# A change to a kernel

A Trainium2 kernel in Tile. Each change is traced through the code before it is run; then its result is given, and at the end why.

## The inputs

The reference program's inputs, by name, type and shape:

~~~text
x: float32 [16, 1024, 256]
adj: int32 [16, 1024, 1024]
L0_gnn_W: float32 [256, 256]
L0_gnn_a: float32 [4, 128]
L1_gnn_W: float32 [256, 256]
L1_gnn_a_src: float32 [4, 64]
L1_gnn_a_dst: float32 [4, 64]
L2_gnn_W: float32 [4, 256, 64]
L2_gnn_a_src: float32 [4, 5, 64]
L2_gnn_a_dst: float32 [4, 5, 64]
L2_gnn_bias: float32 [4, 64]
L2_gnn_ln_gamma: float32 [4, 64]
L2_gnn_ln_beta: float32 [4, 64]
L3_gnn_W: float32 [256, 256]
L3_gnn_a: float32 [1, 512]
~~~

## The kernel

This version passes the check below. Parts that the changes do not touch are left out, as marked.

~~~python
import math
from contextlib import ExitStack
import concourse.bass as bass
import concourse.tile as tile
from concourse import mybir
from concourse.masks import make_identity
from concourse._compat import with_exitstack
F32 = mybir.dt.float32
BF16 = mybir.dt.bfloat16
I32 = mybir.dt.int32
I16 = mybir.dt.int16
FP8 = mybir.dt.float8e4
# ... lines 13 to 16 left out
AX = mybir.AxisListType
P = 128
# ... lines 19 to 40 left out
):
    nc = tc.nc
    B, N, F = x.shape
    H, T, HO = a_src_2.shape
    NB = N // P
    KC = F // P
    HALF = 512
    NH = N // HALF
    SLOPE = (0.2, 0.2, 0.01, 0.2)
    HEADS = (H, H, H, 1)
    NSRC = (H, H, T * H, 1)
    VW = F + T * H
    const = ctx.enter_context(tc.tile_pool(name="const", bufs=1))
    state = ctx.enter_context(tc.tile_pool(name="state", bufs=1))
    work = ctx.enter_context(tc.tile_pool(name="work", bufs=3))
    small = ctx.enter_context(tc.tile_pool(name="small", bufs=4))
    ps_t = ctx.enter_context(tc.tile_pool(name="ps_t", bufs=2, space=bass.MemoryType.PSUM))
    ps_o = ctx.enter_context(tc.tile_pool(name="ps_o", bufs=2, space=bass.MemoryType.PSUM))
    ps_m = ctx.enter_context(tc.tile_pool(name="ps_m", bufs=2, space=bass.MemoryType.PSUM))
    ident = const.tile([P, P], F32, name="ident")
# ... lines 61 to 67 left out
    def rows(src: bass.AP, offset: int, dims: list, name: str, pool, **kw):
        t = pool.tile([P] + [n for _, n in dims], F32, name=name, **kw)
        nc.sync.dma_start(t, bass.AP(tensor=src.tensor, offset=src.offset + offset, ap=[[0, P]] + dims))
        return t
    wa, wd = [], []
    for layer in range(4):
        wa.append(const.tile([P, KC, F + NSRC[layer]], F32, name=f"wa{layer}"))
        wd.append(const.tile([P, KC, NSRC[layer]], F32, name=f"wd{layer}"))
# ... lines 76 to 82 left out
    with tc.tile_pool(name="prep", bufs=3) as prep:
        w3_in = prep.tile([P, KC, F], F32, name="w3_in")
        nc.sync.dma_start(w3_in, w_3.rearrange("(c p) f -> p c f", p=P))
        for k in range(KC):
            pw = ps_m.tile([P, HALF], F32, name="pm")
# ... lines 88 to 90 left out
        def fold(layer: int, row: bass.AP, to: bass.AP, n: int, k: int):
            prod = prep.tile([P, F], F32, name="prod")
            nc.vector.tensor_mul(prod, wa[layer][:, k, :F], row)
            nc.vector.tensor_reduce(to, prod.rearrange("p (h d) -> p h d", h=n), AX.X, ALU.add)
        for side in range(2):
# ... lines 96 to 98 left out
            for k in range(KC):
                for layer, r, n in ((0, r0, H), (1, r1, H), (3, r3, 1)):
                    to = wd[layer][:, k, :] if side else wa[layer][:, k, F:]
                    fold(layer, r if n == 1 else r.rearrange("p h d -> p (h d)"), to, n, k)
            for t in range(T):
                r2 = rows((a_src_2, a_dst_2)[side], t * HO, [[T * HO, H], [1, HO]], f"a2_{side}_{t}", prep, tag="r2")
                for k in range(KC):
                    to = wd[2][:, k, t * H : (t + 1) * H] if side else wa[2][:, k, F + t * H : F + (t + 1) * H]
# ... lines 107 to 149 left out
    def over_rows(layer: int, col: int, to: bass.AP):
        for s in range(NH):
            pb = ps_m.tile([P, HALF], F32, name="pm")
# ... lines 153 to 161 left out
    def attend(layer: int, logits: list, mx: bass.AP, src, po: bass.AP, heads: list, sums: bass.AP):
# ... lines 163 to 165 left out
        src = zeros[:, :n] if src is None else src
# ... lines 167 to 186 left out
    def attention(layer: int, pool, finish):
# ... lines 188 to 192 left out
        for nb in range(NB):
# ... lines 194 to 202 left out
            sums = small.tile([P, H], F32, name="sums")
# ... lines 204 to 212 left out
    def attention_by_type(pool, finish):
        v = v_all[0]
        for h in range(H):
# ... lines 216 to 218 left out
            for nb in range(NB):
# ... lines 220 to 235 left out
                sums = small.tile([P, H], F32, name="sums")
                attend(2, [lt], mx[:, 0:1], None, po, [h], sums)
                inv = small.tile([P, H], F32, name="inv")
                nc.vector.reciprocal(inv[:, 0:1], sums[:, 0:1])
                d = slice(h * HO, (h + 1) * HO)
# ... lines 241 to 249 left out
    def finish_2(nb: int):
        by_head = lambda ap: ap.rearrange("p (h d) -> p h d", h=H)
        wide = lambda ap: ap.unsqueeze(2).to_broadcast([P, H, HO])
# ... lines 253 to 255 left out
        s = small.tile([P, 4, H], F32, name="s")
        nc.vector.tensor_reduce(s[:, 0, :], by_head(o), AX.X, ALU.add)
        nc.vector.tensor_scalar_mul(s[:, 0, :], s[:, 0, :], 1.0 / HO)
# ... lines 259 to 261 left out
        nc.vector.tensor_reduce(s[:, 1, :], by_head(sq), AX.X, ALU.add)
        nc.vector.tensor_scalar(s[:, 2, :], s[:, 1, :], 1.0 / HO, 1e-6, ALU.mult, ALU.add)
# ... lines 264 to 269 left out
    def graph(b, nxt):
        worst = small.tile([P, 1], F32, name="worst")
        nc.vector.tensor_reduce(worst, off01, AX.X, ALU.max)
        pf = ps_m.tile([P, HALF], F32, name="pm")
        nc.tensor.transpose(pf[0:1, :P], worst, ident)
        far_max = small.tile([1, 1], F32, name="far_max")
        nc.vector.tensor_reduce(far_max, pf[0:1, :P], AX.X, ALU.max)
        typed = small.tile([1, 1], I32, name="typed")
        nc.vector.tensor_scalar(typed, far_max, 0.25 * N + 1.0, None, ALU.is_gt)
# ... lines 279 to 283 left out
        with tc.tile_pool(name="l0", bufs=1) as pool:
            attention(0, pool, finish_0)
        if nxt is not None:
            load_x(nxt)
        with tc.tile_pool(name="l1", bufs=1) as pool:
            attention(1, pool, finish_1)
        with tc.If(has_types > 0) as cmp:
            with tc.tile_pool(name="l2t", bufs=1) as pool:
                attention_by_type(pool, finish_2)
        with cmp.Else():
            with tc.tile_pool(name="l2", bufs=1) as pool:
                attention(2, pool, finish_2)
        for nb in range(NB):
            mask(nb, ALU.is_le)
        if nxt is not None:
# ... lines 299 to 303 left out
        with tc.tile_pool(name="l3", bufs=1) as pool:
# ... lines 305 to 310 left out
LEAST = 2.0**-40
LIVE = 4
# ... lines 313 to 318 left out
FETCH = 15000.0
APART = 5000.0
X_APART = 2000.0
LANDS = 8000.0
BY_DVE = 2
ROW_LEAD = 3
STAGGER = 4
V_ONES = 2
STORE = 2000.0
HOLD = 100
DIRECT = 3
FOLD = 25000.0
DELAY = 12000.0
EARLY = 100
EARLY_EDGES = 110
LOADED = 8
ROWS = 1
ATTS = 3
YS = 2
MANY = 4
PACE = 0.0
AHEAD = 52
TURNS = 2
# ... lines 342 to 348 left out
MARGIN = {"PE": M_PE, "ACT": M_ACT, "DVE": M_DVE}
# ... lines 350 to 353 left out
ORDER = (
# ... lines 355 to 361 left out
LATER = 30
LAST = 0
SPREAD = 0
SOONER = 300.0
AT_ONCE = -(10**6)
ACT_STATS = (0,)
SETTLE = 83.0
SECOND = 4000.0
APART_1 = 2000.0
BLOCK = 5000.0
LOOK = 25000.0
WARM = 66
WARM_MAX = 4
# ... lines 375 to 381 stand in the diff
        self.free = dict.fromkeys(("PE", "ACT", "DVE", "POOL", "SP"), 0.0)
        self.now = 0.0
        self.mode = None
        self.last = None
        self.made = {}
    def spend(self, engine: str, busy: float, more: float = 0.0, reads=(), writes=()):
        start = self.free[engine] if engine == self.last else max(self.free[engine], self.now)
        start = max(start, *(self.made.get(name, 0.0) for name in reads), 0.0)
        self.last = engine
        self.free[engine] = start + busy
        self.now = start + busy + more
        for name in writes:
            self.made[name] = self.now
    def cost(self, engine: str, op: str, a: tuple, k: dict):
        size = lambda ap: math.prod(ap.shape[1:])
        aps = [v for v in (*a, *k.values()) if hasattr(v, "shape")]
        n = max(size(v) for v in aps)
        if engine == "PE":
# ... lines 400 to 408 left out
        if op == "dma_start":
            total = math.prod(a[0].shape) * mybir.dt.size(a[0].dtype)
            return (600.0 if engine == "POOL" else 400.0), 2200.0 + total / 180.0
        given = sum(size(v) == 1 for v in aps)
        if engine == "ACT":
            if "accum_out" in k:
                return 328.0 + 0.833 * n + 92.0 * (given - 1), ACT_LATE + 30.0
            if n == 1024:
                return 1000.0, ACT_LATE
            if n <= 64:
                return 100.0 + 0.7 * n + (0.0, 50.0, 187.0)[min(given, 2)], ACT_LATE
            return 50.0 + 0.833 * n + 114.0 * given + (40.0 if given == 2 else 0.0), ACT_LATE
        if engine == "DVE":
# ... lines 422 to 425 left out
            if op == "scalar_tensor_tensor" and n == 512 and not given:
                return 716.0, DVE_LATE
            if op == "scalar_tensor_tensor" and n > 64 or n > 64:
                return 73.0 + 1.042 * n + 52.0 * given, DVE_LATE
# ... lines 430 to 437 left out
    def engine(self, eng, name: str):
        plan = self
        class Timed:
            def __getattr__(self, op):
                call = getattr(eng, op)
                def timed(*a, **k):
                    r = call(*a, **k)
                    aps = [v.tensor.name for v in (*a, *k.values()) if hasattr(v, "shape")]
                    own = [n for n in aps if not n.startswith(LARGE)]
                    plan.spend(name, *plan.cost(name, op, a, k), own[aps[0] in own :], own[: aps[0] in own])
# ... lines 448 to 451 left out
def kernel_body(ctx: ExitStack, tc: tile.TileContext, *args: bass.AP):
    nc = tc.nc
    keep = ctx.enter_context(tc.tile_pool(name="keep", bufs=1))
    wrong = keep.tile([1, 1], I32, name="wrong")
    fast_path(tc, keep, wrong, *args)
    again = nc.values_load(wrong[0:1, 0:1], min_val=0, max_val=1)
# ... lines 458 to 460 left out
def fast_path(
# ... lines 462 to 464 left out
    wrong: bass.AP,
    x: bass.AP,
    adj: bass.AP,
    w_0: bass.AP,
    a_0: bass.AP,
# ... lines 470 to 481 left out
):
    nc = tc.nc
    ctx.enter_context(tc.manual_schedule())
    plan = Plan()
    pe, act, dve, pool, sp = (
        plan.engine(e, name)
        for e, name in (
            (nc.tensor, "PE"),
# ... lines 490 to 492 left out
            (nc.sync, "SP"),
        )
    )
    G, N, F = x.shape
    H, T, HO = a_src_2.shape
    NB = N // P
    KC = F // P
    QUAD = 4
    NQ2 = NB // 2
    SLOPE = (0.2, 0.2, 0.01, 0.2)
    HEADS = (H, H, H, 1)
    LAYERS = len(HEADS)
    WIDTH = [F // n + 2 for n in HEADS]
    VW = max(n * w for n, w in zip(HEADS, WIDTH))
    MAXN = max(HEADS)
    const = ctx.enter_context(tc.tile_pool(name="const", bufs=1))
    ident = const.tile([P, P], F32, name="ident")
    make_identity(nc, ident)
# ... lines 511 to 518 left out
    greatest = const.tile([P, G * LAYERS], F32, name="greatest")
    sums = const.tile([P, G * NB], F32, name="sums")
    def rows(src: bass.AP, offset: int, dims: list):
        return bass.AP(tensor=src.tensor, offset=src.offset + offset, ap=[[0, P]] + dims)
    wa = [const.tile([P, KC, HEADS[i], WIDTH[i]], F32, name=f"wa{i}") for i in range(LAYERS)]
# ... lines 524 to 527 left out
    work = ctx.enter_context(tc.tile_pool(name="work", bufs=2))
    small = ctx.enter_context(tc.tile_pool(name="small", bufs=4))
# ... lines 530 to 534 left out
    def keep_warm(count: int):
        for _ in range(count):
            nc.tensor.transpose(scratch[:, :P], ident, ident)
    keep_warm(WARM)
    class Graph:
        pass
    class Unit:
        pass
    banks = [0.0] * BANKS
    spare = []
    def free_banks():
        if not spare and at_tile[0] == len(tiles) and not covered and opened and all(opened):
            spare.append(0)
            banks.extend(opened[-2:])
        mine = [k for k in range(BANKS) if banks[k] is not None]
        if spare and banks[BANKS + spare[0] % 2] is not None:
            mine.append(BANKS + spare[0] % 2)
        return mine
    def free_bank():
        mine = free_banks()
        return max(1.0, min(banks[k] for k in mine)) if mine else False
    def bank():
        k = min(free_banks(), key=lambda k: banks[k])
        banks[k] = None
        if k >= BANKS:
            spare[0] += 1
            return ps_o.tile([P, 512], F32, name="po"), k
        return ps_p.tile([P, 512], F32, name=f"pp{k}"), k
    def drop(k: int):
        banks[k] = plan.now
    def free_for(u: "Unit"):
        return free_bank() or (u is main[0] and free_wide())
    def bank_for(u: "Unit"):
        if free_bank() and (u is not main[0] or not free_wide() or free_bank() <= free_wide()):
            t, k = bank()
            return t, lambda: drop(k)
        t, k = wide_bank()
        return t[:, :512], lambda: leave_wide(k)
    wide_free = [0.0, 0.0]
    def free_wide():
        return max(1.0, min((t for t in wide_free if t is not None), default=0.0)) if any(t is not None for t in wide_free) else False
    def wide_bank(dt=F32):
        k = wide_free.index(min(t for t in wide_free if t is not None))
        wide_free[k] = None
        return ps_r.tile([P, 4096 // mybir.dt.size(dt)], dt, name=f"r{k}"), k
    def leave_wide(k: int):
# ... lines 581 to 634 stand in the diff
        yield "SP", lambda: (g.b < LIVE or layers[g.b - LIVE][0].g.done) and (
            g.b == 0
            or g.b == 1
            and layers[0][0].g.here
# ... lines 639 to 644 stand in the diff
        for k in range(pieces):
            c, q = k * 2 // pieces, k % (pieces // 2)
            some = slice(q * NB // pieces, (q + 1) * NB // pieces)
            of = x[g.b].rearrange("(q p c) f -> c p q f", p=P, c=2)[c][:, some]
            if k and g.b > 1:
                apart = plan.free["SP"] + X_APART
                yield "SP", lambda: apart
            sp.dma_start(g.x[:, c * NQ2 + some.start : c * NQ2 + some.stop, :], of)
        g.here = plan.now
    def load_edges(g: "Graph"):
        old = layers[g.b - LIVE][-1] if g.b >= LIVE else None
        yield "POOL", lambda: (
# ... lines 657 to 663 stand in the diff
        if g.b:
            near = dram.tile([N, N // 2], BF16, name="near", bufs=2)
            to = near.bitcast(FP8)
# ... lines 667 to 675 stand in the diff
                g.at.append(plan.now + 1000.0)
            g.loaded = g.at[0]
            add(g.until + 2 * STEPS, looked_over(g), g.at[-1] + LOOK)
            add(g.until + 2 * STEPS, settled(g), g.at[-1] + LOOK)
            return
        pieces = pieces_of(g)
        for k in range(0, N, N // pieces):
            yield "POOL", lambda: g.cast
            pool.dma_start(to[k : k + N // pieces, :], adj[g.b, k : k + N // pieces, :])
            g.cast = plan.free["POOL"] + (APART if g.b > 1 else APART_1)
        there = plan.now + (FETCH if g.b <= 1 else LANDS)
        for q in range(NQ2):
            yield "SP", lambda: there
            sp.dma_start(g.edges[:, q, :], near[:, q * P : (q + 1) * P], transpose=True)
        g.loaded = plan.now + 3000.0
        g.at = [g.loaded] * NQ2
        add(g.until + 2 * STEPS, looked_over(g), plan.now)
        add(g.until + 2 * STEPS, settled(g), plan.now)
    def settled(g: "Graph"):
        yield "POOL", lambda: max(g.loaded, 1.0)
        nc.gpsimd.drain()
        plan.spend("POOL", SETTLE * pieces_of(g))
    def pieces_of(g: "Graph"):
        return NB if g.b > 1 else 4
    def looked_over(g: "Graph"):
        e = g.edges.bitcast(FP8)
        for k in range(2 * NQ2):
            yield "ACT", lambda: max(g.loaded, 1.0)
            seen = work.tile([P, N], FP8, name="seen", bufs=1)
            at = g.b * NB + k
            of = e[:, k // 2, (k % 2) * N : (k % 2 + 1) * N]
            act.activation(seen, of, AF.Square, bias=-0.5, accum_out=sums[:, at : at + 1], saturate=False)
        g.checked = True
    def mask(g: "Graph", j: int):
        e = g.edges[:, j % NQ2, :].bitcast(FP8)
        return e.rearrange("p (n r c) -> p r n c", r=2, c=2)[:, :, :, j // NQ2]
# ... lines 712 to 714 left out
    def free_for_all(u: "Unit", count: int):
        if count == 1:
            return free_for(u)
        mine = sorted(banks[k] for k in free_banks())
        return len(mine) >= count and max(1.0, mine[count - 1])
    def normal(es: list, rs: bass.AP):
        u = es[0].u
        for e in es:
            e.hn = []
            for i in range(2):
                at = nb = 2 * e.pair + i
                e.hn.append(work.tile([P, F], F32, name="hn", bufs=2 * TURNS))
                (dve if i and (u is main[0] or either()[1] == "DVE") else pool).tensor_scalar(
                    e.hn[-1], u.g.x[:, nb, :], rs[:, 0, at : at + 1], rs[:, 2, at : at + 1], ALU.add, ALU.mult
                )
# ... lines 730 to 736 stand in the diff
        for e in es:
            ph, e.leave = bank_for(u)
            e.ph = ph.rearrange("p (k i n) -> p k i n", k=KC, i=2)
            for i in range(2):
                for k in range(KC):
                    pe.transpose(e.ph[:, k, i, :], e.hn[i][:, k * P : (k + 1) * P], ident)
            e.turned = plan.now
        for e in es:
            yield "ACT", None, AT_ONCE
            e.hT = work.tile([P, KC, 2 * P], F32, name="hT", bufs=PAIRS)
            act.activation(e.hT, e.ph.rearrange("p k i n -> p k (i n)"), AF.Relu)
            e.leave()
            for i in range(2):
                add(u.until, project(e, i), plan.now)
# ... lines 751 to 757 stand in the diff
                at = i * P + c
                pe.matmul(
                    pv[c : c + P // 2, :width],
                    e.hT[:, k, at : at + P // 2],
                    wa[u.layer][:, k, :, :].rearrange("p h e -> p (h e)"),
                    start=(k == 0),
                    stop=(k == KC - 1),
                )
        e.left -= 1
        e.read = plan.now
        yield "ACT", None, AT_ONCE
        act.copy(u.v[:, 2 * e.pair + i, :width], pv[:, :width])
        left()
        u.left -= 1
        u.there = plan.now
# ... lines 773 to 784 left out
    def prepare(u: "Unit"):
        n, w, layer = u.n, u.w, u.layer
        slope = SLOPE[layer]
        width = n * (w + 2)
        by_act = layer in ACT_STATS and u.g.b >= BY_ACT and (layer < 3 or u.g.b < G - 2)
        yield "ACT" if by_act else "DVE", lambda: (
            (u.held is None or u.held.v_done)
            and u.g.here
            and (u.past is None or len(u.past.finished) == u.past.n)
            and max(u.g.here, *(u.past.finished.values() if u.past else (0.0,)))
        )
        if n > 1 or u.g.b >= G - 2:
# ... lines 797 to 800 left out
        plan.now = max(plan.now, u.g.here)
        xt = u.g.x
        st = small.tile([P, NB, 2, 3], F32, name="st", bufs=2)
        rs = small.tile([P, 3, NB], F32, name="rs", bufs=4)
        if by_act:
            for i in range(2 * NB):
                if i == NB:
                    yield "POOL", None
# ... lines 809 to 811 left out
                seen = work.tile([P, N], FP8, name="seen", bufs=1)[:, : 2 * F].bitcast(BF16)
# ... lines 813 to 818 left out
                    act.activation(seen, xt[:, b, :], AF.Identity, accum_out=st[:, b, 0, 0:1])
            yield "POOL", None
            pool.tensor_scalar(rs[:, 1, :], st[:, :, 1, 0], 1.0 / F, 1e-5, ALU.mult, ALU.add)
            pool.tensor_tensor(rs[:, 2, :], rs[:, 1, :], neg_half, ALU.pow)
        else:
            for i in range(NB):
                if i:
                    yield "DVE", None
                dve.bn_stats(st[:, i].rearrange("p c s -> p (c s)"), xt[:, i, :])
# ... lines 828 to 833 stand in the diff
                all(e.turned for e in pairs[-TURNS : len(pairs) - TURNS + count])
                and max([1.0] + [e.turned for e in pairs[-TURNS : len(pairs) - TURNS + count]])
            )
            es = []
            for k in range(count):
                e = Unit()
                e.u, e.pair, e.turned, e.left, e.at = u, pair + k, False, 2, len(pairs)
                pairs.append(e)
                es.append(e)
            g = normal(es, rs)
            add(u.until, g, 0.0, next(g))
        yield "DVE", lambda: not u.left and u.there
# ... lines 846 to 853 left out
        dve.tensor_reduce(mx, v[:, :, :, w : w + 2].rearrange("p b h c -> p c h b"), AX.X, ALU.max)
        if u is main[0]:
            keep_warm(WARM_MAX)
        yield "PE", free_bank
        pm, k = bank()
        turned(pm, mine[:, 1, :])
        yield "DVE", None, AT_ONCE
        top = small.tile([P, 1], F32, name="top", bufs=3)
        dve.tensor_reduce(top, pm[:, : P // 2], AX.X, ALU.max)
        drop(k)
        yield "ACT", None
        act.activation(
            diag[:, : 4 * n].rearrange("p (f c) -> p f c", f=2),
            ident.rearrange("p (f c) -> p f c", f=2)[:, :, : 2 * n],
# ... lines 868 to 870 left out
        yield "PE", free_bank, u.until
        if u is main[0]:
            keep_warm(WARM_TOP)
        pa, k = bank()
        for half in range(0, P, P // 2):
            pe.matmul(pa[half : half + P // 2, : 4 * n], ones, diag[:, : 4 * n])
        yield "DVE", None, AT_ONCE
        c = small.tile([P, 4, MAXN], F32, name="c", bufs=2)
        S, D, U, L = (c[:, i, :n] for i in range(4))
        dve.tensor_reduce(c[:, 0:2, :n], pa[:, : 4 * n].rearrange("p (f c h) -> p c h f", f=2, c=2), AX.X, ALU.max)
        drop(k)
        wide = lambda ap: ap.unsqueeze(2).to_broadcast([P, n, NB])
        arg = small.tile([P, 5, MAXN, NB], F32, name="arg", bufs=2)[:, :, :n, :]
        eng, name = (dve, "DVE") if u is main[0] else either()
        yield name, None, u.until
        eng.tensor_sub(arg[:, 0], s, wide(S))
        u.fac = small.tile([P, 2, n, NB], F32, name=f"fac{n}", bufs=3)
        def others():
            eng, name = (dve, "DVE") if u is main[0] else either()
# ... lines 890 to 902 left out
            yield "POOL", None
            add(u.until, flatten(u, v), plan.now)
        add(u.until, others(), plan.now)
        yield "ACT", None, u.until
        near_end = mine[:, 0, : n * NB].rearrange("p (h b) -> p h b", h=n)
        act.activation(near_end, arg[:, 0], AF.Exp, scale=1.0 - slope)
        u.inv = small.tile([P, n, NB], F32, name=f"inv{n}", bufs=3)
        direct = u is main[0] or n == 1 and u.g.b >= G - DIRECT
        if direct:
            emptied = lambda: n > 1 or u.before is None or len(u.before.ps) == u.before.many * NB
# ... lines 913 to 925 stand in the diff
                add(u.until + LATE, last_layer(u), plan.now)
                return
            else:
                yield "DVE", None, AT_ONCE
                over = units.tile([P, N], F32, name="rows_one", bufs=1)
                dve.tensor_copy(over, pr)
                leave_wide(k)
                u.row.append((over, plan.now))
                add(u.until + LATE, last_layer(u), plan.now)
                return
        yield "PE", free_bank, u.until
        pr, k = bank()
        turned(pr, mine[:, 0, :])
        yield "DVE", None, AT_ONCE
        row = small.tile([P, P // 2], F32, name="row", bufs=1)
        dve.tensor_copy(row, pr[:, : P // 2])
        drop(k)
        yield "SP", None, u.until
        line = dram.tile([MAXN * NB, P], F32, name="line")
        for half in range(0, P, P // 2):
            sp.dma_start(line[: n * NB, half : half + P // 2], row[half : half + n * NB])
        flat = line[: n * NB]
        for h in range(len(u.row), n):
            yield "SP", lambda: (u.before is None or len(u.before.ps) == u.before.many * NB) if n == 1 else taken(ROWS, 4 * u.turn + h)
            if n > 1:
                over = units.tile([P, N], F32, name="rows", bufs=ROWS)
            else:
                over = units.tile([P, N], F32, name="rows_one", bufs=1)
            sp.dma_start(over, bass.AP(tensor=flat.tensor, offset=flat.offset + h * N, ap=[[0, P], [1, N]]))
            u.row.append((over, plan.now))
        if n == 1:
            add(u.until + LATE, last_layer(u), plan.now)
    def turned(to, of):
        for half in range(0, P, P // 2):
            pe.matmul(to[half : half + P // 2, : P // 2], of, ident[:, half : half + P // 2])
    def taken(count: int, k: int):
        k -= count
        return k < 0 or main[k // H].weighed > k % H
    def with_bias(u: "Unit", v: bass.AP):
        yield "POOL", lambda: not flats or (flats[-1].gathered == 2 * H and flats[-1].last)
        flats.append(u)
        u.vals = units.tile([P, NB, VW], F32, name="v_flat", bufs=1)
        to = u.vals.rearrange("p b (h e) -> p b h e", h=u.n)
        bias = bias_r.rearrange("p (h e) -> p h e", h=u.n)
        for b in range(0, NB, 2):
            if b:
                yield "POOL", None
            pool.tensor_add(
                to[:, b : b + 2, :, : u.w],
                v[:, b : b + 2, :, : u.w],
                bias.unsqueeze(1).to_broadcast([P, 2, u.n, u.w]),
            )
        u.biased = plan.now
    def flatten(u: "Unit", v: bass.AP):
        to = v
        if u.layer == 2:
            yield "POOL", lambda: hasattr(u, "biased") and u.biased
            to = u.vals.rearrange("p b (h e) -> p b h e", h=u.n)
        flat = u.fac[:, 1].rearrange("p h b -> p b h")
        for b in range(0, NB, 2):
            eng, name = either()
            yield name, None
            eng.tensor_mul(
                to[:, b : b + 2, :, : u.w],
                to[:, b : b + 2, :, : u.w],
                flat[:, b : b + 2].unsqueeze(3).to_broadcast([P, 2, u.n, u.w]),
            )
        pool.tensor_copy(to[:, :, :, u.w], flat)
        u.flat = plan.now
    half_n = N // 2
# ... lines 996 to 998 left out
    def room():
        return min((t for t in p_free if t is not None), default=None)
    def numerators():
        k = p_free.index(room())
        p_free[k] = None
        p_holds[k] = 2
        return probs.tile([P, N], F32, name=f"p{k}"), k
    def leave(k: int, holds: int = 1):
        p_holds[k] -= holds
        if not p_holds[k]:
            p_free[k] = plan.now
    rowed = [0]
    flats = []
    def row_due():
        if rowed[0] == len(main) * H or rowed[0] * NB - at_tile[0] > ROW_LEAD or not free_wide():
# ... lines 1014 to 1021 left out
        u.across[h] = r, k, plan.now
        u.weighed += 1
    def cover(u: "Unit", h: int, j: int):
        r, at, _ = u.across[h]
# ... lines 1026 to 1071 left out
    def gather():
        u, i, h, j, p, slot, _ = covered.pop(reach()[1])
# ... lines 1074 to 1079 left out
        at = h * (w + 2)
        for q in range(QUAD):
            for c in range(0, P, P // 2):
                pe.matmul(
                    po[c : c + P // 2, q, :],
                    p[:, q * P + c : q * P + c + P // 2],
                    u.vals[:, j, at : at + w + 1],
# ... lines 1087 to 1090 left out
        leave(slot)
        g[1] += 1
        if g[1] == NB:
            u.gathered, u.last = u.gathered + 1, plan.now
            u.v_done = u.v_done or u.shared and u.gathered == 2 * H
# ... lines 1096 to 1098 left out
    room_for_y = lambda: len(ys) < YS or (ys[-YS] is not None and max(1.0, ys[-YS]))
    taking = {}
    def evacuate(u: "Unit", i: int, h: int, po, turn: int):
        w = u.w
        q = slice(i * QUAD, (i + 1) * QUAD)
        yield "ACT" if u.shared else "DVE", lambda: finishing[0] < ATTS or (u, h) in taking
# ... lines 1105 to 1108 left out
        if u.shared:
            act.copy(att[:, q, :], po)
# ... lines 1111 to 1121 left out
    def either():
        idle = at_tile[0] == len(tiles) and plan.free["DVE"] <= plan.free["POOL"] + SOONER
        return (dve, "DVE") if idle else (pool, "POOL")
    def finish(u: "Unit", h: int, att, total):
        n, w = u.n, u.w
        at = h * (w + 2)
        wide = lambda ap: ap.unsqueeze(2).to_broadcast([P, NB, w])
        row = lambda ap: ap[:, h * w : (h + 1) * w].unsqueeze(1).to_broadcast([P, NB, w])
        xs = u.g.x[:, :, h * w : (h + 1) * w]
        eng, name = either()
        if u.shared:
            yield "DVE", None
# ... lines 1134 to 1139 left out
        if u.layer == 2:
            eng.tensor_add(att, att, u.v[:, :, at : at + w])
            u.added += 1
            u.v_done = u.added == n
            yield "DVE", None
            s = small.tile([P, 4, NB], F32, name="s", bufs=ATTS)
            st = small.tile([P, NB, 2, 3], F32, name="st64", bufs=ATTS)
# ... lines 1147 to 1151 left out
            if name == "DVE":
                yield "DVE", None
# ... lines 1154 to 1163 left out
                yield name, None
            eng.tensor_mul(att, att, row(gamma_r))
            eng.tensor_add(att, att, row(beta_r))
        eng.tensor_add(xs, att, xs)
        finishing[0] -= 1
        u.finished[h] = plan.now
        if len(u.finished) == n:
            u.spent = True
            yield "DVE", None
# ... lines 1173 to 1178 stand in the diff
            and hasattr(u, "flat")
            and at_tile[0] >= u.gate
            and not row_due()
            and (late[0] < LATE_TILES or (at_tile[0] == len(tiles) and room() is not None and late[0] < TILES - 1))
        )
        free = lambda: due() and free_wide() and max(u.g.loaded, u.ready, free_wide())
        soon = lambda: u.ready and at_tile[0] == len(tiles) and room() and late[0] < TILES - 1 and max(u.ready, room())
        begun = at_tile[0]
        part = N // u.many
        for i in range(u.many):
            if i == 1:
                add(u.until + LATE_SUMS, last_sums(u), plan.now)
            for j in range(0, NB, u.many):
                if u.kept:
                    yield "DVE", soon
                    late[0] += 1
                    cover_late(u, i, j, u.kept[0][:, i * part : (i + 1) * part])
                    continue
                yield "ACT", free, begun + LATE + int((i * NB + j) * SPREAD)
                late[0] += 1
                r, at = wide_bank()
                act.copy(r[:, :part], u.row[0][0][:, i * part : (i + 1) * part])
                yield "DVE", room, at_tile[0]
                cover_late(u, i, j, r[:, :part])
                leave_wide(at)
        if u.kept:
            leave_wide(u.kept[1])
    def last_sums(u: "Unit"):
        w = u.w
        begun = at_tile[0]
        half = NB // u.many
        def adds(po, nb: int, j: int):
            tile_of, slot, there = u.ps[nb // half * NB + j]
            q = nb % half
            plan.now = max(plan.now, there)
# ... lines 1214 to 1221 left out
            if q == half - 1:
                late[0] -= j % u.many == u.many - 1
                leave(slot)
        def result(po, nb: int):
# ... lines 1226 to 1228 left out
            ys.append(None)
            dve.scalar_tensor_tensor(y, po[:, :w], inv, u.g.x[:, nb, :], ALU.mult, ALU.add)
            return y
        last = u is layers[-1][-1]
        def leaves(po, k, nb: int):
            yield "DVE", room_for_y
# ... lines 1235 to 1237 left out
            else:
# ... lines 1239 to 1242 left out
                ys.append(None)
                yield "ACT", None
                act.activation(y, po[:, :w], AF.Copy, scale=inv)
            drop(k)
            if not last:
                eng, name = either()
                yield name, None
                eng.tensor_add(y, y, u.g.x[:, nb, :])
            made = plan.now + (0.0 if last else STORE)
            yield "SP", lambda: made
            sp.dma_start(rows_of(out[u.g.b])[nb // NQ2, nb % NQ2], y)
            ys[mine] = plan.now
            u.out += 1
            if u.out == NB:
# ... lines 1257 to 1262 stand in the diff
        if last:
            yield "PE", lambda: there(0) and free_bank() and len(banks) > BANKS and all(t is not None for t in banks) and max(there(0), *banks)
            free = [bank() for _ in range(4)]
            for j in range(NB):
                if j:
                    yield "PE", lambda: there(j)
                for nb in range(half):
                    adds(free[nb][0], nb, j)
            for nb in range(half):
                add(-(10**6), leaves(free[nb][0], free[nb][1], nb), plan.now)
            first = half
        for nb in range(first, NB):
            for j in range(NB):
                t = nb // half * NB + j
                yield "PE", lambda: there(t) and (j or free_bank()) and max(there(t), 0.0 if j else free_bank()), begun + int((nb * NB + j) * PACE) + LATE_SUMS
                if j == 0:
                    po, k = bank()
# ... lines 1280 to 1289 stand in the diff
            u = Unit()
            u.g, u.layer, u.n, u.w = g, layer, HEADS[layer], F // HEADS[layer]
            u.finished, u.row, u.weighed, u.spent, u.left = {}, [], 0, False, NB
            u.ps, u.out = [], 0
            u.many = 2 if b == G - 1 else MANY
            u.across, u.gathered, u.v_done, u.added = {}, 0, False, 0
            u.gate, u.kept = 0, None
            u.shared, u.ready = layer < 2, 0.0
            layers[b].append(u)
    main = [layers[b][k] for b, k in ORDER]
    assert G == len(ORDER) // 3 and len(set(ORDER)) == len(ORDER)
    STEPS = H * NB
    turn = {(u.g.b, u.layer): k * STEPS for k, u in enumerate(main)}
    turn_of = {u: k for k, u in enumerate(main)}
    begins = []
    for b, us in enumerate(layers):
        us[0].g.until = turn[b, 0] - LOADED
        begins.append((turn[b, 0] - EARLY, load(us[0].g), us[0].g.until))
        begins.append((turn[b, 0] - EARLY_EDGES, load_edges(us[0].g), us[0].g.until))
        for k, u in enumerate(us):
            u.past = us[k - 1] if k else None
            if u.n > 1:
                at = turn[b, k] // STEPS
                u.turn = at
                u.held = main[at - 3] if at >= 3 else None
                u.until = turn[b, k]
                begins.append((turn[b, k] - AHEAD, prepare(u), u.until))
            else:
                u.held = layers[b - V_ONES][k] if b >= V_ONES else None
                u.before = layers[b - 1][k] if b else None
                if b >= G - 2:
                    u.held = main[b - G - 1] if len(main) > 2 else None
                if b == G - 3:
                    u.gate = len(main) * STEPS - HOLD
                u.until = turn[b, 2] + 2 * STEPS + STEPS // 2 if b < G - 1 else -(10**5)
# ... lines 1325 to 1330 stand in the diff
        jobs.append([until, ready, *(first or next(gen))[:2], gen])
    first = sorted(range(NB), key=lambda j: (j % NQ2, j))
    tiles = [(u, h, j) for u in main for h in range(H) for j in (first if u is main[0] else range(NB))]
    while True:
        while begins and (begins[0][0] <= at_tile[0] or not jobs):
            _, gen, until = begins.pop(0)
            add(until, gen, 0.0)
        can = []
        def offer(engine, ready, until, what):
            can.append((max(plan.free[engine], ready), until, engine, what))
        if row_due():
            offer("ACT", row_due(), at_tile[0], "row")
        if at_tile[0] < len(tiles) and room() is not None:
            u, h, j = tiles[at_tile[0]]
            if h in u.across and u.g.loaded and u.ready:
                offer("DVE", max(u.across[h][-1], u.g.at[j % NQ2], u.ready, room()), at_tile[0] + SLACK, "cover")
        first = reach()
        if first:
            offer("PE", first[0], at_tile[0] + SLACK, "gather")
        for job in jobs:
            ready = job[3] is None or job[3]()
# ... lines 1352 to 1355 left out
        if not can:
            assert not jobs and not begins and at_tile[0] == len(tiles), "nothing can go on"
            break
        best = {}
        for e in ("SP", "POOL", "DVE", "ACT", "PE"):
# ... lines 1361 to 1365 left out
        plan.now, plan.last = when, None
        if what == "row":
# ... lines 1368 to 1370 left out
            at_tile[0] += 1
        elif what == "gather":
            gather()
        else:
            step = next(what[4], None)
            if step is None:
                jobs.remove(what)
            else:
# ... lines 1379 to 1395 stand in the diff
    "L0_gnn_W",
    "L0_gnn_a",
    "L1_gnn_W",
    "L1_gnn_a_src",
    "L1_gnn_a_dst",
    "L2_gnn_W",
    "L2_gnn_a_src",
    "L2_gnn_a_dst",
# ... lines 1404 to 1409 left out
def build(shapes):
    import concourse.bacc as bacc
    nc = bacc.Bacc("TRN2", target_bir_lowering=False, num_devices=1)
    args = [
        nc.dram_tensor(f"in_{n}_dram", s, mybir.dt.from_np(t), kind="ExternalInput").ap() for n, s, t in shapes
    ]
    args.append(nc.dram_tensor("out_0_dram", shapes[0][1], F32, kind="ExternalOutput").ap())
# ... lines 1417 to 1426 left out
~~~

## The check

Each version is built for the chip and then run in the instruction-level simulator with its race detector on. The run must end, and the outputs must be finite and agree with the reference within bounds. A version can fail by a data race, a semaphore race, a deadlock, NaN or inf, wrong values, a read of memory that it has not written, or a refusal by the build. The simulator fills memory that was never written with NaN and refuses most reads of bytes that still belong to an earlier tile. Tile gives a tile its slot at its first write; tiles of one tag take their slots in the order in which the code first writes them, while other ready work may be reordered; a deadlock over slots is found when the kernel is built. The race detector takes semaphore waits and drains, with what follows from them, as order. Queue order serves between TensorE's matmuls and transposes, except in the row-tile case below; on another engine it does not order a compute instruction's write after an earlier compute instruction's read, whatever the distance. It also counts as data races, when nothing orders them, two engines on one PSUM bank and 32-partition quadrant, reads included; two matmuls from different row tiles of one tiling mode into one bank and quadrant; and two Pool instructions in which different Q7 cores both read or both write the same 16 partitions, the cores being counted from each operand's start partition. A wait on an engine's compute instruction covers its earlier compute instructions. Most reads of SBUF or PSUM bytes last written under another tensor's name are refused, padding included.

## Change 1, to the kernel above

~~~diff
--- before.py
+++ after.py
@@ -375,7 +375,7 @@
 WARM_TOP = 5
 WARM_ROW = 6
 BY_ACT = 2
-FOLD_POOL = (1, 2, 3)
+DIRECT_HEADS = 2
 LARGE = ("v_", "x_cur", "mask", "sums", "near", "greatest", "p0", "p1", "p2", "p3", "p4", "p5", "p6", "p7", "p8", "p9", "r_", "po", "pl", "pp", "row", "hT", "raw", "inv")
 class Plan:
     def __init__(self):
@@ -581,54 +581,74 @@
         wide_free[k] = plan.now
     folded = {}
     def weights(layer: int):
-        yield "SP", lambda: layers[0][0].g.x is not None and (DELAY * layer + 1.0)
+        own = layers[0][0]
+        yield "SP", lambda: own.g.x is not None and (
+            layer == 0 or own.row and len(own.row) > DIRECT_HEADS and own.row[DIRECT_HEADS][1] + DELAY * (layer - 1) + 1.0
+        )
         p, slot = numerators()
         n = HEADS[layer]
         w = F // n
-        a = p[:, : 2 * F].rearrange("p (c h e) -> p c h e", c=2, h=n)
-        prod = p[:, 2 * F : 3 * F].rearrange("p (h e) -> p h e", h=n)
-        vectors = (
-            [(a_0, c * HO, [[2 * HO, H], [1, HO]]) for c in range(2)],
-            [(e, 0, [[HO, H], [1, HO]]) for e in (a_src_1, a_dst_1)],
-            [(e, 0, [[T * HO, H], [1, HO]]) for e in (a_src_2, a_dst_2)],
-            [(a_3, c * F, [[F, 1], [1, F]]) for c in range(2)],
-        )[layer]
+        given, turned_w = (p[:, i * KC * F : (i + 1) * KC * F].rearrange("p (c f) -> p c f", c=KC) for i in range(2))
+        edge = small.tile([P, 32], F32, name="edge", bufs=1)
+        dve.memset(edge, 0.0)
         if n == 1:
-            there, other = numerators()
-            there = there[:, : KC * F].rearrange("p (c f) -> p c f", c=KC)
-            sp.dma_start(there, w_3.rearrange("(c p) f -> p c f", p=P))
-        for k in range(KC):
-            f = slice(k * P, (k + 1) * P)
-            if n > 1:
-                of = (
-                    w_2[:, f, :].rearrange("h p e -> p h e")
-                    if layer == 2
-                    else (w_0, w_1)[layer][f, :].rearrange("p (h e) -> p h e", h=H)
+            turned_w = given
+        if layer == 2:
+            for k in range(KC):
+                sp.dma_start(
+                    given[:, k].rearrange("p (h e) -> p h e", h=H),
+                    w_2[:, k * P : (k + 1) * P, :].rearrange("h p e -> p h e"),
                 )
-                sp.dma_start(wa[layer][:, k, :, :w], of)
-        for c in range(2):
-            sp.dma_start(a[:, c], rows(*vectors[c]))
+        else:
+            sp.dma_start(given, (w_0, w_1, None, w_3)[layer].rearrange("(c p) f -> p c f", p=P))
+        part = lambda src, offset, dims: bass.AP(tensor=src.tensor, offset=src.offset + offset, ap=dims)
+        if n == 1:
+            of_edge = edge[:, : 2 * KC].rearrange("p (k c) -> p k c", k=KC)
+            for c in range(2):
+                sp.dma_start(of_edge[:, :, c], part(a_3, c * F, [[1, P], [P, KC]]))
+        else:
+            of_edge = edge[:, : KC * 2 * n].rearrange("p (k c) -> p k c", k=KC)
+            for i in range(2):
+                to = edge[i * HO : (i + 1) * HO, 2 * i : 2 * i + 24].rearrange("p (k z) -> p k z", z=12)
+                for c in range(2):
+                    src, offset, apart = (
+                        (a_0, i * 2 * HO + c * HO, 2 * HO),
+                        ((a_src_1, a_dst_1)[c], i * HO, HO),
+                        ((a_src_2, a_dst_2)[c], i * T * HO, T * HO),
+                    )[layer]
+                    sp.dma_start(to[:, :, c], part(src, offset, [[1, HO], [2 * apart, KC]]))
         if layer == 2:
             for t, e in ((bias_r, bias_2), (gamma_r, gamma_2), (beta_r, beta_2)):
                 sp.dma_start(t, rows(e, 0, [[1, F]]))
         landed = plan.now + (FOLD if layer else 4000.0)
+        yield "PE", lambda: free_bank() and max(landed, free_bank())
+        pw, at = bank()
+        for k in range(KC):
+            for c in range(KC):
+                to = c * KC + k
+                pe.transpose(pw[:, to * P : (to + 1) * P], given[:, k, c * P : (c + 1) * P], ident)
+        yield "ACT", None, AT_ONCE
         if n == 1:
-            for k in range(KC):
-                yield "PE", lambda: free_bank() and max(landed, free_bank())
-                pw, at = bank()
+            act.copy(wa[layer][:, :, 0, :F], pw.rearrange("p (k f) -> p k f", k=KC))
+        else:
+            act.copy(turned_w, pw.rearrange("p (c f) -> p c f", c=KC))
+            act.copy(wa[layer][:, :, :, :w], given.rearrange("p k (h e) -> p k h e", h=n))
+        drop(at)
+        yield "PE", free_bank, AT_ONCE + 1
+        pa, at = bank()
+        for k in range(KC):
+            for half in range(0, P, P // 2):
                 for c in range(KC):
-                    pe.transpose(pw[:, c * P : (c + 1) * P], there[:, c, k * P : (k + 1) * P], ident)
-                yield "DVE", None, AT_ONCE
-                dve.tensor_copy(wa[layer][:, k, 0, :F], pw[:, :F])
-                drop(at)
-            leave(other, 2)
-        for c in range(2):
-            for k in range(KC):
-                name = "POOL" if layer in FOLD_POOL else "DVE"
-                yield name, lambda: landed
-                (pool if layer in FOLD_POOL else dve).tensor_mul(prod, wa[layer][:, k, :, :w], a[:, c])
-                yield "DVE", None
-                dve.tensor_reduce(wa[layer][:, k, :, w + c], prod, AX.X, ALU.add)
+                    pe.matmul(
+                        pa[half : half + P // 2, k * 2 * n : (k + 1) * 2 * n],
+                        turned_w[:, c, k * P + half : k * P + half + P // 2],
+                        of_edge[:, c],
+                        start=(c == 0),
+                        stop=(c == KC - 1),
+                    )
+        yield "ACT", None, AT_ONCE
+        act.copy(wa[layer][:, :, :, w : w + 2], pa[:, : KC * 2 * n].rearrange("p (k h c) -> p k h c", k=KC, h=n))
+        drop(at)
         leave(slot, 2)
         folded[layer] = plan.now
     def load(g: "Graph"):
@@ -639,6 +659,7 @@
             and layers[0][0].g.here + SECOND
             or g.b > 1
             and layers[g.b - 1][0].g.here
+            and len(layers[0][0].row) > DIRECT_HEADS
         )
         g.x = graphs.tile([P, NB, F], F32, name="x_cur")
         pieces = NB if g.b > 1 else 2
@@ -657,7 +678,8 @@
             (old is None or len(old.ps) == old.many * NB and old.g.checked)
             and (g.b == 0 or layers[g.b - 1][0].g.loaded)
             and (g.b > 1 or g.here)
-            and max(1.0, plan.now if old is None else old.ps[-1][2])
+            and (g.b != 1 or len(layers[0][0].g.at) == NQ2)
+            and max(1.0, plan.now if old is None else old.ps[-1][2], *(layers[0][0].g.at if g.b == 1 else ()))
         )
         g.cast = 1.0
         g.edges = graphs.tile([P, NQ2, N], BF16, name="mask")
@@ -667,9 +689,12 @@
         if g.b == 0:
             pool.tensor_copy(sums[:, 0:1], g.x[:, NB - 1, 0:1])
             blocks = [dram.tile([N, P], BF16, name=f"block{q}", bufs=1) for q in range(NQ2)]
+            begun = plan.now
             for q in range(NQ2):
+                if q == NQ2 // 2:
+                    yield "POOL", lambda: g.centred and max(1.0, g.centred)
                 pool.dma_start(blocks[q].bitcast(FP8), adj[0, :, q * 2 * P : (q + 1) * 2 * P])
-            there = [plan.now + BLOCK * (q + 1) for q in range(NQ2)]
+            there = [begun + BLOCK * (q + 1) for q in range(NQ2)]
             for q in range(NQ2):
                 yield "SP", lambda: there[q]
                 sp.dma_start(g.edges[:, q, :], blocks[q], transpose=True)
@@ -730,7 +755,8 @@
         made = plan.now + HN_LATE
         before = [pairs[e.at - PAIRS] for e in es if e.at >= PAIRS]
         yield "PE", lambda: (
-            free_for_all(u, len(es))
+            (u is main[0] or rowed[0])
+            and free_for_all(u, len(es))
             and not any(e.left for e in before)
             and max(made, free_for_all(u, len(es)), *(e.read for e in before))
         )
@@ -751,7 +777,7 @@
     def project(e, i: int):
         u = e.u
         width = u.n * (u.w + 2)
-        yield "PE", lambda: u.layer in folded and free_for(u) and max(folded[u.layer], free_for(u))
+        yield "PE", lambda: u.layer in folded and (u is main[0] or rowed[0]) and free_for(u) and max(folded[u.layer], free_for(u))
         pv, left = bank_for(u)
         for k in range(KC):
             for c in range(0, P, P // 2):
@@ -828,6 +854,7 @@
             eng, name = (dve, "DVE") if u is main[0] else either()
             yield name, None
             merged(st, rs, F, 1e-5, eng)
+            u.g.centred = plan.now
         count = 1 if u is main[0] or n == 1 and u.g.b == G - 1 else JOINED
         for pair in range(0, NB // 2, count):
             yield "POOL", lambda: (
@@ -913,13 +940,16 @@
             yield "PE", lambda: emptied() and free_wide(), u.until
             if u is main[0]:
                 keep_warm(WARM_ROW)
-            pr, k = wide_bank()
-            for b in range(NB):
-                pe.matmul(pr[:, b * P : (b + 1) * P], near_end[:, 0, b : b + 1].to_broadcast([P, P]), ident)
+            for h in range(DIRECT_HEADS if n > 1 else 1):
+                pr, k = wide_bank()
+                for b in range(NB):
+                    pe.matmul(pr[:, b * P : (b + 1) * P], near_end[:, h, b : b + 1].to_broadcast([P, P]), ident)
+                if n > 1:
+                    u.row.append((None, plan.now))
+                    u.across[h] = pr, k, plan.now
+                    rowed[0] = u.weighed = h + 1
             if n > 1:
-                u.row.append((None, plan.now))
-                u.across[0] = pr, k, plan.now
-                rowed[0] = u.weighed = 1
+                pass
             elif at_tile[0] == len(tiles):
                 u.kept = pr, k
                 u.row.append((None, plan.now))
@@ -1173,6 +1203,7 @@
             at = u.g.b * LAYERS + u.layer
             inv = u.inv.rearrange("p h b -> p (h b)")
             dve.tensor_reduce(greatest[:, at : at + 1], inv, AX.X, ALU.add)
+            summed.append(plan.now)
     def last_layer(u: "Unit"):
         due = lambda: (
             u.ready
@@ -1257,6 +1288,7 @@
                 yield "DVE", None
                 at = u.g.b * LAYERS + u.layer
                 dve.tensor_reduce(greatest[:, at : at + 1], u.inv[:, 0, :], AX.X, ALU.add)
+                summed.append(plan.now)
                 u.spent = u.g.done = True
         there = lambda t: len(u.ps) > t and u.ps[t][2]
         first = 0
@@ -1280,10 +1312,22 @@
                 adds(po, nb, j)
             add(-(10**6), leaves(po, k, nb), plan.now)
         u.v_done = True
+    bad = small.tile([P, 4], F32, name="bad", bufs=1)
+    summed = []
+    def others_right():
+        yield "DVE", lambda: len(summed) == G * LAYERS - 1 and all(us[0].g.checked for us in layers) and max(summed)
+        few = greatest[:, : G * LAYERS - 1]
+        dve.tensor_scalar(few, few, 1.0 / LEAST, None, ALU.is_le)
+        dve.tensor_reduce(bad[:, 0:1], few, AX.X, ALU.min)
+        yield "DVE", None
+        dve.tensor_scalar(sums, sums, N / 4.0, None, ALU.not_equal)
+        dve.tensor_reduce(bad[:, 1:2], sums, AX.X, ALU.max)
+        dve.tensor_tensor(bad[:, 3:4], bad[:, 1:2], bad[:, 0:1], ALU.is_ge)
+        dve.tensor_scalar(bad[:, 3:4], bad[:, 3:4], 1.0, None, ALU.add)
     layers = []
     for b in range(G):
         g = Graph()
-        g.here, g.x, g.at = 0.0, None, []
+        g.here, g.x, g.at, g.centred = 0.0, None, [], 0.0
         g.b, g.loaded, g.done, g.left, g.checked = b, False, False, NB, False
         layers.append([])
         for layer in range(LAYERS):
@@ -1325,6 +1369,7 @@
                 begins.append((turn[b, 2] + STEPS // 2, prepare(u), u.until))
     for layer in range(LAYERS):
         begins.append((-(10**6), weights(layer), turn[0, min(layer, 2)] + (layer > 2) * STEPS - 5 * STEPS // 4))
+    begins.append((len(main) * STEPS, others_right(), 10**6))
     begins.sort(key=lambda e: e[0])
     jobs = []
     def add(until, gen, ready, first=None):
@@ -1379,17 +1424,10 @@
                 wait = 0.0 if step[0] == engine else MARGIN.get(step[0], 40.0) if at_tile[0] < len(tiles) else 40.0
                 what[0] = step[2] if len(step) > 2 else what[0]
                 what[1:4] = [(when if step[0] == engine else plan.now) + wait, *step[:2]]
-    bad = small.tile([P, 4], F32, name="bad", bufs=1)
-    nc.vector.tensor_scalar(greatest, greatest, 1.0 / LEAST, None, ALU.is_le)
-    nc.vector.tensor_reduce(bad[:, 0:1], greatest, AX.X, ALU.min)
-    nc.vector.tensor_scalar(bad[:, 0:1], bad[:, 0:1], 1.0, None, ALU.not_equal)
-    nc.vector.tensor_scalar(sums, sums, N / 4.0, None, ALU.not_equal)
-    nc.vector.tensor_reduce(bad[:, 1:2], sums, AX.X, ALU.max)
-    nc.vector.tensor_tensor(bad[:, 2:3], bad[:, 0:1], bad[:, 1:2], ALU.max)
+    nc.vector.tensor_scalar(bad[:, 2:3], greatest[:, G * LAYERS - 1 :], 1.0 / LEAST, bad[:, 3:4], ALU.is_le, ALU.is_lt)
     pb = ps_p.tile([P, 512], F32, name="pp0")
     nc.tensor.transpose(pb[0:1, :P], bad[:, 2:3], ident)
-    nc.vector.tensor_reduce(bad[0:1, 3:4], pb[0:1, :P], AX.X, ALU.max)
-    nc.vector.tensor_copy(wrong, bad[0:1, 3:4])
+    nc.vector.tensor_reduce(wrong, pb[0:1, :P], AX.X, ALU.max)
 _INS = [
     "x",
     "adj",
~~~

### Trace

1. Hunks in order.
 - Constants: `FOLD_POOL` goes, `DIRECT_HEADS = 2` comes.
 - `weights`: rewritten. It uses a `p` slot as `given`/`turned_w`, a new `small` tile `edge` [P,32] with `bufs=1`, one bank `pw`, one bank `pa`, and new start conditions.
 - `load`: graphs beyond 1 wait for row 2 of the first unit.
 - `load_edges`: graph 1 waits for the times in `g.at`; graph 0 pauses halfway for `centred`.
 - `normal`, `project`: gates on `rowed[0]`.
 - `prepare`: sets `centred`; the direct row is made for two heads in two wide PSUM tiles.
 - `finish`, `leaves`: `summed.append`.
 - `others_right`: most of the final check moves earlier; tail shortened.

2. Sizes. `pw[:, to * P : (to + 1) * P]` with `to = c * KC + k` must fit 512 columns, and `z=12` over 24 columns needs KC = 2. So F = 256, and with `edge[i * HO : ...]` covering P in two parts, HO = 64, H = 4. The special case `n == 1024` and the slices `i * KC * F` (512 each) fit N = 1024, NB = 8, STEPS = 32.

3. Are the edge indices right? Partition half i of chunk k belongs to head 2k+i. The matmul reads `of_edge[:, c]`, 8 columns per chunk, head h side s at 2h+s. So the wanted column is 8k + 2(2k+i) + s = 12k + 2i + s. The view `edge[..., 2 * i : 2 * i + 24]` with z=12 gives exactly that. The last column is 15 for k=1, i=1, s=1. Sources step `2 * apart` per k from `i * apart`, matching heads 2k+i. Zeros elsewhere come from `dve.memset(edge, 0.0)`, so nothing unwritten is read.

4. Is the product right? The transpose of `given[:, k, c*P:]` lands at block c*KC+k, so `turned_w[:, c, k*P + half]` holds features of chunk c by input row. Contracting over c gives W·a for row k*P+half. For layer 3, `turned_w = given` is w_3 with rows as the contraction, and `wa` receives the transpose; both agree. `start=(c == 0)` clears bits over the bank and two quadrants, but each (k, half) pair finishes before the next begins, so no open group is lost.

5. Direct heads. Two calls of `wide_bank` follow a test for one, `free_wide()`. Is the second slot free? `wide_free` has two entries; before this, only projections of `main[0]` borrow them, and each calls `left()` before `u.left` falls, which prepare awaits. Both are back. `u.row` gets two entries, `rowed[0]` ends at 2, and the row loop starts at h = 2, where `taken(1, 2)` tests `main[0].weighed > 1`: 2 > 1.

6. Final check. `bad[:, 3:4]` is (sums bad >= all good) + 1, so 1 when right, 2 otherwise; `(last ok) < that` is 0 only if all is well. The wait `len(summed) == G * LAYERS - 1` can be met before the last unit appends, since that unit's output follows long after. The moved reads of `sums` wait in the plan for `checked`, with Tile adding the semaphores.

7. The `edge` tile. Tag `edge` has one slot and four users. Its life in layer 1 runs from the memset in the first step to the last `pe.matmul(... of_edge[:, c] ...)`. Does another layer's memset get emitted inside that life?
 Layer 1 starts at R + 1, R being `own.row[2][1]`, since `DELAY * (layer - 1)` is 0. Layer 2 starts at R + 12001, layer 3 at R + 24001.
 Layer 1 then issues one DMA for `given` and four for `edge`, about 5 × 400 ns on SP, and sets `landed = plan.now + FOLD`, with FOLD = 25000. Its transposes are therefore offered no earlier than about R + 27000, and the matmuls after an ACT copy later still.
 The first yield of layer 2 asks for `own.row` and the time alone. Nothing asks that layer 1 be in `folded`. So the memset for layer 2 is written in the code at about R + 12000, and that of layer 3 at about R + 24000, both before the layer 1 matmuls.

8. What does Tile do with that? With one slot, the second memset must wait until the first tile is released, and release needs every access of it, the layer 1 matmuls included. `tc.manual_schedule()` with the `Plan` suggests that each engine keeps the written order. On DVE the layer 2 memset is followed by the covers of the following 15000 ns. The PE instructions written between R + 12000 and R + 27000 include `gather()` of those covers, and the layer 1 matmuls stand behind them. So DVE memset 2 waits for PE matmul 1; PE matmul 1 stands behind a gather; that gather waits for a cover behind memset 2. This closes a cycle.

9. Might layer 0 overlap too? It cannot: R exists only after layer 0 was folded. And could the plan put layer 2 off past 27000? Its selection lines are left out, but SP would have to be busy 15000 ns, and a few 400 ns DMA issues do not do that. Other one-slot tiles with long lives carry guards: `rows` has `taken(ROWS, ...)`, `v_flat` has the test on `flats`. `edge` has none.

10. `numerators()` in `weights` is called without asking `room()`, and now while covers run. With no free slot, `p_free.index(None)` would take a held one, whose release likewise lies ahead. The pool count is left out, so this is only a second possible route to the same end.

11. Remaining gates. `rowed[0]` is set by `main[0]`, which is exempt from it; `centred` is set on the branch that graph 0 takes, as BY_ACT is 2; `load` waits on `row`, which needs only graph 0. None is circular.

12. Weighing. The arithmetic, banks and final check come out right. The single `edge` slot, rewritten 12000 ns apart while each life exceeds 25000 ns, should make a wait cycle, found at build. The uncertainty is whether order within an engine is really kept under the manual schedule. The forecast is a deadlock.

Verdict before the run: it deadlocks (chance of passing: 30 in 100).

### Result

The version deadlocked.

~~~text
DeadlockException: Deadlock detected!
Tile edge_825 (needed by I-826, InstMemset from kernel.py::444) is waiting for a slot of tag 'edge' (without tag= or offset=, a tile's tag is its name) of pool 'small' (bufs=1); all of that tag's slots are held by edge_586.
If the tiles on a line above must be live at the same time, raise bufs= for their tag or give some of them another tag.
  line 1462, in kernel: nc = build([(n, a.shape, a.dtype) for n, a in arrays.items()])
  line 1455, in build: with tile.TileContext(nc) as tc:
~~~

## Trying a fix

Step 7 found it, with the cycle of step 8: edge_825, first written by I-826, is likely layer 2's tile, and edge_586 layer 1's. Layers 1 to 3 overlap, so `edge` needs three slots. Step 10's unguarded `numerators()` is the same slip; `room()` now guards it.

~~~diff
--- before.py
+++ after.py
@@ -583,5 +583,5 @@
     def weights(layer: int):
         own = layers[0][0]
-        yield "SP", lambda: own.g.x is not None and (
+        yield "SP", lambda: own.g.x is not None and room() is not None and (
             layer == 0 or own.row and len(own.row) > DIRECT_HEADS and own.row[DIRECT_HEADS][1] + DELAY * (layer - 1) + 1.0
         )
@@ -590,5 +590,5 @@
         w = F // n
         given, turned_w = (p[:, i * KC * F : (i + 1) * KC * F].rearrange("p (c f) -> p c f", c=KC) for i in range(2))
-        edge = small.tile([P, 32], F32, name="edge", bufs=1)
+        edge = small.tile([P, 32], F32, name="edge", bufs=3)
         dve.memset(edge, 0.0)
         if n == 1:
~~~

Layers 0, 1 and 2 take the three slots, and layer 3 takes that of layer 0, whose matmuls are written before row 2 exists; no memset then waits for a later matmul. The cost is 256 bytes more per partition in `small`, whose total is not printed. The `room()` test only delays a start when every `p` slot is held. A second fault behind the deadlock remains possible, but the arithmetic held in the trace, so a pass is likelier. Chance of passing: 77 in 100.

The patched version was refused by the build.

~~~text
ValueError: Not enough space for pool "small" with 5.21875 kb per partition, max_allocated=0 in MemoryType.SB. There was 5.15625 kb per partition left
  Pool allocated at kernel.py:529
  line 1462, in kernel: nc = build([(n, a.shape, a.dtype) for n, a in arrays.items()])
  line 1456, in build: kernel_body(tc, *args)
~~~

### A second try, on top of the first

The first try's diagnosis is not refuted, but its patch fell short on space: the build refused pool `small` before any deadlock report. The message gives 5.21875 kb needed against 5.15625 kb left, so 0.0625 kb, or 64 bytes per partition, is missing. One `edge` slot is 32 columns of 4 bytes, 128 bytes; two slots instead of three bring the pool to 5.09375 kb. With two slots, layers 0 and 1 hold one each, layer 2 takes that of layer 0, and layer 3 needs that of layer 1. Its plan time, R + 24001, comes before layer 1's matmuls, past R + 27000. This repair therefore holds back layer 3's memset until layer 1 is in `folded`, which is set after those matmuls are written.

~~~diff
--- before.py
+++ after.py
@@ -583,5 +583,5 @@
     def weights(layer: int):
         own = layers[0][0]
-        yield "SP", lambda: own.g.x is not None and room() is not None and (
+        yield "SP", lambda: own.g.x is not None and room() is not None and (layer < 2 or layer - 2 in folded) and (
             layer == 0 or own.row and len(own.row) > DIRECT_HEADS and own.row[DIRECT_HEADS][1] + DELAY * (layer - 1) + 1.0
         )
@@ -590,5 +590,5 @@
         w = F // n
         given, turned_w = (p[:, i * KC * F : (i + 1) * KC * F].rearrange("p (c f) -> p c f", c=KC) for i in range(2))
-        edge = small.tile([P, 32], F32, name="edge", bufs=3)
+        edge = small.tile([P, 32], F32, name="edge", bufs=2)
         dve.memset(edge, 0.0)
         if n == 1:
~~~

Two slots fit with 64 bytes to spare, unless a later pool needs more than that. Each `edge` memset now follows in the code the last matmul of the layer two before it, so the slot wait points backwards and closes no cycle. Layer 1's fold waits for nothing of layer 3, so the new gate cannot stall the plan. Layer 3 starts a few thousand planned nanoseconds later. A fault hidden until now stays possible, since neither run reached the simulator. Chance of passing: 77 in 100.

The patched version passed the check.

The run confirms that two `edge` slots with the `layer - 2 in folded` test fit and remove the deadlock; the patched version was not run on a chip. The patch cures the fault and gives up the overlap of layer 3's first steps with layer 1's fold.

The `room()` test is not proven: no run shows every `p` slot held. "the same slip" is too strong, since `numerators()` was called without that test before the change. The first try's "`edge` needs three slots" is false: two slots with the test on `folded` suffice.

## Why change 1 failed

Tile frees a slot only when every access of its tile is done, so a first write that finds no free slot waits for the last access of the earlier tile. Where that access itself stands behind the waiting write, neither can go on. Before the change there was no `edge`: the vectors lay in each layer's own `p` slot, held until `leave(slot, 2)`.

The first try met a second rule: a pool's total, each tag counted `bufs` times, must fit the space left on a partition.

On a chip. The build stops while the instructions are being ordered, so no program exists and nothing reaches a chip.

The trace in hindsight. Step 7 decided it, by comparing the 12000 between starts with the 25000 before use; step 9 rightly found no guard.

One step is false. Step 5: "only projections of `main[0]` borrow them". The transposes in `normal` also take a bank by `bank_for(u)`. Its conclusion holds, since `e.leave()` runs before `project` is added.

Step 8's ring rests on a guess about `manual_schedule()` and on left-out lines of `cover`; the result confirms the held slot but not each link. Step 9 leaned on left-out selection lines, and the message settles that a later user's memset did come while the slot was still held.

Step 12's "each life exceeds 25000 ns" is too wide: it holds for layers 1 to 3, while layer 0 waits `4000.0` in place of `FOLD`.

To carry over. When generators that start at planned times share a tag, compare the gap between the start of one user and that of the user `bufs` places later with the time from first write to last access. Where the gap is shorter, look for a guard that places the later first write behind the earlier user's last access.
